# A change to a kernel

A Trainium2 kernel in raw Bass. Each change is traced through the code before it is run; then its result is given, and at the end why.

## The inputs

The reference program's inputs, by name, type and shape:

~~~text
x: float32 [2, 1024, 256]
ctx_1024: float32 [2, 77, 256]
g_xattn: float32 [2]
g_ffn: float32 [2]
L0_xattn_Wq: float32 [256, 256]
L0_xattn_Wk: float32 [256, 256]
L0_xattn_Wv: float32 [256, 256]
L0_xattn_lambda_q1: float32 [8]
L0_xattn_lambda_q2: float32 [8]
L0_xattn_lambda_k1: float32 [8]
L0_xattn_lambda_k2: float32 [8]
L0_ffn_W1: float32 [256, 64]
L0_ffn_b1: float32 [64]
L0_ffn_W2: float32 [64, 8]
L0_ffn_b2: float32 [8]
L0_ffn_Wa: float32 [8, 256, 1024]
L0_ffn_Wb: float32 [8, 1024, 256]
L1_xattn_Wq: float32 [256, 256]
L1_xattn_bq: float32 [256]
L1_xattn_Wo: float32 [256, 256]
L1_xattn_bo: float32 [256]
L1_ffn_w_gate: int32 [768, 256]
L1_ffn_w_up: int32 [768, 256]
L1_ffn_w_down: int32 [256, 768]
~~~

## The kernel

This version passes the check below. Parts that the changes do not touch are left out, as marked.

~~~python
from contextlib import ExitStack
import concourse.bass as bass
from concourse import mybir
F32 = mybir.dt.float32
F32R = mybir.dt.float32r
I32 = mybir.dt.int32
U32 = mybir.dt.uint32
ALU = mybir.AluOpType
ACT = mybir.ActivationFunctionType
AX_X = mybir.AxisListType.X
P = 128
B, T, D, S = 2, 1024, 256, 77
NT = 512
J = B * T // NT
TT = NT // P
KC = D // P
G = D // 32
HEADS = (32, 16)
NS = tuple(h // G for h in HEADS)
DV = 16
SCALE = (8 ** -0.5, 16 ** -0.5)
LAMBDA_INIT = 0.8
EPS = 1e-5
NZ, TOPK, RH, FF = 8, 3, 64, 1024
FC = FF // P
Z = B * TOPK
HID = 768
HC = HID // P
DEQ = 1.0 / 127.0
ATT0, FFN0, ATT1, FFN1 = range(4)
SMALL = 13
LAG = 2
ROWS = 96
WIDE = 64
BOTH = (0, 1, 6, 7)
def weave(main, side):
    out = []
    for n, step in enumerate(main):
        out.append(step)
        out += side.get(n, [])
    return out
def spread(side, steps, first, last):
    for i, s in enumerate(steps):
        side.setdefault(first + i * (last - first) // len(steps), []).append(s)
def attention_tile(a, j, side, fillers, left):
    out, gaps = [], {}
    def gap(u):
        gaps.setdefault(u, []).append(len(out))
    for u in range(HEADS[a] // 2):
        out.append(("attend", a, j, u))
        gap(u)
        if u % 2:
            if left:
                done = left.pop(0)
                out.append(("values",) + done)
                gap(u)
                out.append(("outputs",) + done)
                if done[2] % 2:
                    out.append(("mix", a, done[1], done[2] // 2))
                gap(u)
            left.append((a, j, u // 2))
        out += side.get(u, [])
    at = {}
    for filler, first, last in fillers:
        places = [g for u in range(first, last) for g in gaps[u]]
        for i, step in enumerate(filler):
            at.setdefault(places[i * len(places) // len(filler)], []).append(step)
    whole = list(at.get(0, []))
    for i, step in enumerate(out):
        whole.append(step)
        whole += at.get(i + 1, [])
    return whole
def attention_end(left):
    out = []
    while left:
        done = left.pop(0)
        out += [("values",) + done, ("outputs",) + done]
        if done[2] % 2:
            out.append(("mix", done[0], done[1], done[2] // 2))
    return out
def plan():
    def units(a):
        return 8 if a == 0 else 4
    def maxima(a, j, c):
        half = units(a) // 2
        return [("max", a, j, t, c * half + u) for t in range(TT) for u in range(half)]
    def norm(stage, j):
        return [("stats", stage, j, t) for t in range(TT)] + [("norm", stage, j)]
    def norm_in(side, at, stage, j, gap, turn_gap):
        for i, step in enumerate(norm(stage, j)):
            side.setdefault(at + i // 2, []).append(step)
        side.setdefault(at + 2 + gap, []).append(("scale", stage, j))
        side.setdefault(at + 2 + gap + turn_gap, []).append(("turn", stage, j))
    def keys(a, first, last):
        return [("keys", a, i) for i in range(first, last)]
    def moves(a, j):
        return [("q_move", a, j, c) for c in range(KC)]
    steps = norm(ATT0, 0) + [("weights_split", 1), ("weights_split", 0), ("scale", ATT0, 0), ("turn", ATT0, 0)]
    steps += keys(0, 0, 1) + [("query", 0, 0)] + moves(0, 0) + norm(ATT0, 1) + keys(0, 1, 3) + [("heads", 0, 0)]
    first, second = maxima(0, 0, 0), maxima(0, 0, 1)
    steps += [("scale", ATT0, 1)] + first[:6] + [("turn", ATT0, 1)] + first[6:] + [("coefficients",)] + keys(0, 3, 5)
    steps += [("negmax", 0, 0, 0), ("query", 0, 1), ("q_move", 0, 1, 0)] + second[:10]
    left = []
    for j in range(J):
        side = {}
# ... lines 106 to 108 left out
        if j + 1 < J:
            fillers.append((maxima(0, j + 1, 0), 6, 12))
            side.setdefault(12, []).append(("negmax", 0, j + 1, 0))
            side.setdefault(6 if j else 3, []).append(("q_move", 0, j + 1, 1))
            if j == 0:
                side.setdefault(12, []).append(("heads", 0, 1))
# ... lines 115 to 118 left out
        if j:
            norm_in(side, 4, FFN0, j - 1, 2, 2)
            side.setdefault(9, []).append(("residual", j - 1))
        if j + 2 < J:
            norm_in(side, 8, ATT0, j + 2, 2, 2)
            side.setdefault(15, []).extend([("query", 0, j + 2), ("q_move", 0, j + 2, 0)])
        if j == 2:
            side.setdefault(12, []).append(("route", 0, 0))
            side.setdefault(13, []).extend([("route", 0, 1), ("zone_load", 0)])
            side.setdefault(5, []).append(("wo_split",))
        if j == 3:
# ... lines 130 to 133 left out
    side = {}
    per = 2 * FC
    for z in range(Z - 1):
        for f in range(FC):
            side.setdefault(per * z + FC + f + LAG, []).append(("zone_split", z + 1, f))
        if z + 2 < Z:
            side.setdefault(per * z + FC + FC - 1 + LAG, []).extend([("zone_load", z + 2), ("zone_load2", z + 2)])
    for f in range(FC // 2, FC):
        side.setdefault(f - FC // 2, []).append(("zone_split", 0, f))
    side.setdefault(1, []).extend(norm(FFN0, 3))
    side.setdefault(3, []).append(("scale", FFN0, 3))
    side.setdefault(5, []).extend([("turn", FFN0, 3), ("residual", 3)])
    side.setdefault(12, []).append(("route", 1, 0))
    side.setdefault(13, []).append(("route", 1, 1))
    for j in range(3):
        end = per * (TOPK * (j // 2) + TOPK - 1) + FC * (j % 2 + 1) - 1
        side.setdefault(end + LAG, []).append(("evac", FFN0, j))
        side.setdefault(end + LAG + 1, []).append(("out", FFN0, j))
    b1 = per * TOPK
    norm_in(side, b1 + 2, ATT1, 0, 1, 2)
    side.setdefault(b1 + 9, []).extend([("query", 1, 0)] + moves(1, 0))
    norm_in(side, b1 + 8, ATT1, 1, 1, 2)
    side.setdefault(b1 + 16, []).extend([("query", 1, 1)] + moves(1, 1))
    for j in range(2):
        for c in range(KC):
            at = b1 + 14 + 14 * j + 7 * c
            spread(side, maxima(1, j, c), at, at + 6)
            side.setdefault(at + 7, []).append(("negmax", 1, j, c))
    side.setdefault(b1 + 43, []).extend(norm(ATT1, 2))
    side.setdefault(b1 + 45, []).append(("scale", ATT1, 2))
    side.setdefault(b1 + 47, []).append(("turn", ATT1, 2))
    steps += weave([("zone", s) for s in range(per * Z)], side)
    steps += [("zone_end",), ("evac", FFN0, 3), ("query", 1, 2), ("out", FFN0, 3)]
    for j in range(J):
        side, fillers = {}, []
        if j == 0:
            side.setdefault(0, []).extend(norm(ATT1, 3))
            side.setdefault(5, []).extend([("ffn_load", 0), ("ffn_load", 1)])
            side.setdefault(2, []).append(("scale", ATT1, 3))
            side.setdefault(4, []).append(("turn", ATT1, 3))
            side.setdefault(3, []).append(("q_move", 1, 2, 0))
            side.setdefault(7, []).append(("q_move", 1, 2, 1))
        if j == 1:
            side.setdefault(1, []).append(("ffn_split", 0, 0))
            side.setdefault(3, []).append(("ffn_split", 0, 1))
            side.setdefault(4, []).append(("ffn_load", 2))
            side.setdefault(5, []).append(("query", 1, 3))
            side.setdefault(6, []).extend([("q_move", 1, 3, 0), ("ffn_split", 1, 0)])
            side.setdefault(7, []).append(("ffn_split", 1, 1))
            fillers += [(maxima(1, 2, 0), 0, 3), (maxima(1, 2, 1), 4, 7)]
            side.setdefault(4, []).append(("negmax", 1, 2, 0))
            side.setdefault(7, []).append(("negmax", 1, 2, 1))
        if j == 2:
            side.setdefault(0, []).append(("q_move", 1, 3, 1))
            side.setdefault(1, []).append(("ffn_split", 2, 0))
            side.setdefault(3, []).append(("ffn_split", 2, 1))
            fillers += [(maxima(1, 3, 0), 1, 5), (maxima(1, 3, 1), 5, 8)]
            side.setdefault(5, []).append(("negmax", 1, 3, 0))
        if j == 3:
            side.setdefault(0, []).append(("negmax", 1, 3, 1))
        if j:
            side.setdefault(5, []).append(("turn_mix", j - 1))
            side.setdefault(7, []).append(("project", j - 1))
        if j > 1:
            norm_in(side, 0, FFN1, j - 2, 1, 1)
        steps += attention_tile(1, j, side, fillers, left)
    steps += attention_end(left)
    steps += norm(FFN1, 2)
    side = {0: [("scale", FFN1, 2)], 1: [("turn", FFN1, 2)], 3: [("turn_mix", 3)], 5: [("project", 3)],
            6: norm(FFN1, 3), 8: [("scale", FFN1, 3)], 10: [("turn", FFN1, 3)]}
    for j in range(J - 1):
        side.setdefault(HC * (j + 1) - 1 + LAG, []).append(("evac", FFN1, j))
        side.setdefault(HC * (j + 1) + LAG, []).append(("out", FFN1, j))
    steps += weave([("gated", s) for s in range(HC * J)], side)
    steps += [("gated_end",), ("evac", FFN1, 3), ("out", FFN1, 3)]
    return steps
def slots_of(step):
    kind = step[0]
    n = {"turn": KC, "query": KC, "max": 1, "negmax": 1, "route": 1, "out": 2, "turn_mix": KC,
         "project": 2, "keys": 1}.get(kind, 0)
    return [step + (i,) for i in range(n)]
def flamingo(nc, x, ctx_t, g_x, g_f, wq0, wk0, wv0, lq1, lq2, lk1, lk2, w1, b1, w2, b2, wa, wb,
             wq1, bq, bq_c, bq_g, wo, bo, wg, wu, wd, ident_in, pick_in, out):
    PLAN = plan()
    order, aux, seen = {}, {}, {}
    home, uses, turn_now, banks, lent = {}, [0, 0, 0], 0, 3, []
    for step in PLAN:
        order[step] = seen.get(step[0], 0)
        seen[step[0]] = order[step] + 1
        if step[0] in ("zone", "gated"):
            banks = 2
        elif step == ("attend", 1, 0, 0):
# ... lines 226 to 234 left out
    before = {key for step in PLAN[:first_zone] for key in slots_of(step)}
    LENT = [[key for key in lent if key in before], [key for key in lent if key not in before]]
    ctx = ExitStack()
    with ctx:
        top = [16512]
        def at(name, shape, dt, offset):
            return nc.alloc_sbuf_tensor_at(name, shape, dt, offset=offset)
        def place(name, shape, dt):
            n = 4
            for s in shape[1:]:
                n *= s
            t = at(name, shape, dt, top[0])
            top[0] += -(-n // 32) * 32
            return t
        X = place("X", [P, J * TT, D], F32)
        XN = place("XN", [P, TT, D], F32)
        XH = place("XH", [P, J, KC, NT], F32R)
        XL = place("XL", [P, J, KC, NT], F32R)
        QH = place("QH", [P, KC, NT], F32R)
        QL = place("QL", [P, KC, NT], F32R)
        QG = [place(f"QG{i}", [P, G, NT], F32R) for i in range(2)]
# ... lines 256 to 259 left out
        KALL = [KA0, KA1]
        KA = [k[:, 0:B * h * S].rearrange("p (b h n) -> p b h n", b=B, h=h) for k, h in zip(KALL, HEADS)]
        KT1 = place("KT1", [P, G, B * S], F32R)
        VALL = [place(f"V{a}", [P, B * D // DV * (DV + 1) + 32 - DV - 1], F32) for a in range(2)]
        V = [v[:, 0:B * D // DV * (DV + 1)].rearrange("p (b h d) -> p b h d", b=B, h=D // DV) for v in VALL]
        p_at = top[0]
        PB = [place(f"PB{i}", [P, 2, NT], F32) for i in range(2)]
        o_at = top[0]
        O = [place(f"O{i}", [P, 8, TT, 32], F32) for i in range(2)]
        MIX = place("MIX", [P, TT, D], F32)
        YS = place("YS", [P, KC, NT], F32)
# ... lines 271 to 275 left out
        NM = place("NM", [P, 2, TT, HEADS[0]], F32)
        NMT = place("NMT", [32 + HEADS[0] // 2, NT], F32R)
        ident = place("ident", [P, P], F32)
        pick = place("pick", [P, sum(NS)], F32)
        BOG = place("BOG", [P, D], F32)
        CF = place("CF", [P, HEADS[0]], F32)
        TG = place("TG", [P, 5], F32)
        GIN = place("GIN", [P, 4], F32)
        LAM2 = place("LAM2", [P, 6], F32)
        BQC = place("BQC", [P, KC], F32)
        BQD = place("BQD", [P, G], F32)
        ST = place("ST", [P, TT, 6], F32)
        MV = place("MV", [P, TT, 2], F32)
        RSTD = place("RSTD", [P, 4, TT], F32)
        AB = place("AB", [P, 2, TT], F32)
        NHALF = place("NHALF", [P, TT], F32)
        RZ = place("RZ", [P, 2, 8, TT], F32)
        POOLED = place("POOLED", [P, KC, J], F32)
        RHID = place("RHID", [RH, 2], F32)
# ... lines 295 to 298 left out
        RT = place("RT", [P, 6, 8], F32)
        RI = place("RI", [P, B, 8], U32)
        WK = place("WK", [P, B, TOPK], F32)
        big = top[0]
        WSA = place("WSA", [P, KC, FF], F32)
        WSB = place("WSB", [P, FC, D], F32)
        split_at = top[0]
        WAH = place("WAH", [P, KC, FF], F32R)
        WAL = place("WAL", [P, KC, FF], F32R)
        WBH = place("WBH", [P, FC, D], F32R)
        WBL = place("WBL", [P, FC, D], F32R)
# ... lines 310 to 313 left out
        WDH = place("WDH", [P, KC, G, 3, 32], F32R)
        WDL = place("WDL", [P, KC, G, 3, 32], F32R)
        WVH = place("WVH", [P, KC, D], F32R)
        WVL = place("WVL", [P, KC, D], F32R)
        CH = place("CH", [P, KC, B * S], F32R)
        CL = place("CL", [P, KC, B * S], F32R)
        CR = place("CR", [P, KC, B * S], F32)
        WOR = place("WOR", [P, KC, D], F32)
        assert top[0] <= pb3_at, top[0]
        top[0] = big
        WKR = place("WKR", [P, KC, D], F32)
        WVR = place("WVR", [P, KC, D], F32)
        WQR = place("WQR", [P, KC, D], F32)
        WQ1R = place("WQ1R", [P, KC, D], F32)
        BQR = place("BQR", [P, D], F32)
        BOR = place("BOR", [P, D], F32)
        LAM = place("LAM", [P, 4, 8], F32)
        pb_at = split_at - 8 * NT
        assert top[0] <= pb_at
        KT = [KT0, KT1]
        ka_end = ka_at + 4 * (B * HEADS[1] * S + WIDE)
        PB2 = [[at(f"PB0{i}", [P, 2, NT], F32, o) for i, o in enumerate((pb_at, pb3_at))],
               [at(f"PB1{i}", [P, 2, NT], F32, ka_end + 8 * NT * i) for i in range(2)]]
        WOH = at("WOH", [P, KC, D], F32R, wq_at)
        WOL = at("WOL", [P, KC, D], F32R, wq_at + 2048)
        HH = [at(f"HH{i}", [P, NT], F32R, p_at + 2048 * i) for i in range(2)]
        HL = [at(f"HL{i}", [P, NT], F32R, p_at + 4096 + 2048 * i) for i in range(2)]
        HF = [at(f"HF{i}", [P, NT], F32, ka_at + 4 * (B * HEADS[1] * S + WIDE) + 2048 * i) for i in range(2)]
        SG = [at(f"SG{i}", [P, NT], F32, qg1_at + 2048 * i) for i in range(2)]
        top[0] = big
        WI = [place(f"WI{i}", [P, KC * HID], I32) for i in range(2)]
        WGH = place("WGH", [P, KC, HID], F32R)
        WGL = place("WGL", [P, KC, HID], F32R)
        WUH = place("WUH", [P, KC, HID], F32R)
        WUL = place("WUL", [P, KC, HID], F32R)
        WNH = place("WNH", [P, HC, D], F32R)
        WNL = place("WNL", [P, HC, D], F32R)
        assert top[0] <= 229368, top[0]
        SC = ctx.enter_context(nc.psum_tensor("SC", [P, 2, 2, NT], F32))
        PV = ctx.enter_context(nc.psum_tensor("PV", [P, 2, NT], F32))
        AUX = ctx.enter_context(nc.psum_tensor("AUX", [P, 2, NT], F32))
        def sem(name):
            return ctx.enter_context(nc.semaphore(name))
# ... lines 357 to 372 left out
        var_ready, rstd_ready, xn_ready = sem("var_ready"), sem("rstd_ready"), sem("xn_ready")
# ... lines 374 to 376 left out
        pv_set, pb_set = sem("pv_set"), sem("pb_set")
        rz_ready, mixed, mix_hi = sem("rz_ready"), sem("mixed"), sem("mix_hi")
        r_max, r_exp, r_done = sem("r_max"), sem("r_exp"), sem("r_done")
        h_ready, act_done, hl_ready, y_done, ys_ready = (sem(n) for n in ("h_ready", "act_done", "hl_ready", "y_done", "ys_ready"))
# ... lines 381 to 386 left out
        def filled(eng, key):
            eng.wait_ge(aux_ready, aux[key] + 1)
        def used(eng, key):
            eng.wait_ge(aux_free[home[key][0]], home[key][1] + 1)
        def query_moved(eng, n, c):
            eng.wait_ge(q_moved[n % 2][c], 16 * sum(6 if m in BOTH else 12 for m in range(n % 2, n + 1, 2)))
            if n in BOTH:
                eng.wait_ge(pool_moved[n][c], 16 * 6)
        def ffn_half(i, h):
            n = KC if i < 2 else HC
            rows = slice(n // 2 * h, n // 2 * (h + 1))
            return (((WGH, WGL), (WUH, WUL), (WNH, WNL))[i],
                    WI[i % 2][:, :].rearrange("p (c n) -> p c n", c=n)[:, rows, :], rows)
        def bank(key):
            n = home[key][0]
            return AUX[:, n, :] if n < 2 else PV[:, 1, :]
        def frees(key):
            return aux_free[home[key][0]]
        units = [HEADS[a] // 2 for a in range(2)]
        def unit(a, j, u):
            return (J * units[0] if a else 0) + units[a] * j + u
        def probs(n):
            return PB[n % 4] if n % 4 < 2 else PB2[0 if n < A0_UNITS else 1][n % 4 - 2]
        def oct_of(a, j, o):
            return unit(a, j, 0) // 4 + o
        A0_UNITS, ALL_UNITS = unit(1, 0, 0), unit(1, J, 0)
        PER = 2 * FC
        ZSTEPS, GSTEPS = PER * Z, HC * J
        NORMS = [s for s in PLAN if s[0] == "norm"]
        OUTS = [s for s in PLAN if s[0] == "out"]
        EVACS = [s for s in PLAN if s[0] == "evac"]
        def zone_end_of(j):
            return PER * (TOPK * (j // 2) + TOPK - 1) + FC * (j % 2 + 1)
        block = ctx.enter_context(nc.Block())
        @block.sync
        def _(sp):
            def chunks(ap):
                return ap.rearrange("(c p) n -> p c n", p=P)
# ... lines 425 to 433 left out
            for step in PLAN:
                kind = step[0]
                if kind == "q_move":
                    _, a, j, c = step
                    n = J * a + j
# ... lines 439 to 467 left out
                elif kind == "zone_load2":
                    z = step[1]
                    if z == 0:
                        sp.wait_ge(pv_done, A0_UNITS // 2)
                    second = wb[bass.ds(e, 1)].rearrange("a (f p) n -> p (a f) n", p=P)
                    sp.dma_start(WSB[:, FC // 2:FC, :], second[:, FC // 2:FC, :]).then_inc(late_in, 16)
                elif kind == "ffn_load":
                    i = step[1]
                    sp.wait_ge(y_done, ZSTEPS)
                    sp.wait_ge(zsplit_done, FC * Z)
                    if i == 2:
                        sp.wait_ge(fsplit_done, 2)
                    dst = WI[i % 2][:, :].rearrange("p (c n) -> p c n", c=HC if i == 2 else KC)
                    sp.dma_start(dst, chunks((wg, wu, wd)[i])).then_inc(ffn_in[i], 16)
                elif kind == "out" and step[1] == FFN1:
                    j = step[2]
                    for i in range(2):
# ... lines 485 to 488 left out
        def _(pool):
            def spread_row(ap):
                return ap.rearrange("(a n) -> a n", a=1).to_broadcast([P, ap.shape[0]])
# ... lines 492 to 500 left out
            def lo_part(dst, raw, hi):
                return pool.tensor_tensor(dst, raw, hi.bitcast(F32), ALU.subtract)
            pool.memset(NHALF[:, :], -0.5).then_inc(pool_set, 1)
            for v in VALL:
                pool.memset(v[:, :], 0.0).then_inc(pool_set, 1)
            pool.wait_ge(pool_set, 3)
# ... lines 507 to 517 left out
            for step in PLAN:
                kind = step[0]
                if kind == "norm":
                    n = order[step]
                    pool.wait_ge(var_ready, n + 1)
                    pool.tensor_tensor(RSTD[:, 1, :], RSTD[:, 0, :], NHALF[:, :], ALU.pow).then_inc(pool_step, 1)
                    chain += 1
                    pool.wait_ge(pool_step, chain)
                    pool.tensor_tensor(RSTD[:, 3, :], RSTD[:, 2, :], RSTD[:, 1, :], ALU.mult).then_inc(rstd_ready, 1)
                elif kind == "residual":
                    j = step[1]
                    pool.wait_ge(gates_done, 1)
                    pool.wait_ge(xn_ready, order["norm", FFN0, j] + 1)
                    pool.tensor_scalar(AB[:, 0, :], RSTD[:, 1, :], TG[:, 2:3], 1.0, ALU.mult, ALU.add).then_inc(pool_step, 1)
                    pool.tensor_scalar(AB[:, 1, :], RSTD[:, 3, :], TG[:, 2:3], 1.0, ALU.mult, ALU.mult).then_inc(pool_step, 1)
# ... lines 533 to 539 left out
                            chain += 1
                    ins.then_inc(added, 1)
                elif kind == "q_move" and J * step[1] + step[2] in BOTH:
                    _, a, j, c = step
                    n = J * a + j
                    if n >= 2:
                        pool.wait_ge(sc_ready, unit((n - 2) // J, (n - 2) % J, 0) + units[(n - 2) // J] * (c + 1) // KC)
                    used(pool, ("query", a, j, c))
                    for r in range(2, 4):
                        for q, src in enumerate((QH, QL, QH)):
                            pool.dma_start(QG[n % 2][32 * q:32 * q + 32, 4 * c + r, :].bitcast(F32),
                                           src[32 * r:32 * r + 32, c, :].bitcast(F32)).then_inc(pool_moved[n][c], 16)
                elif kind == "weights_split" and step[1] == 2:
                    pool.wait_ge(split_hi, 5)
                    lo_part(WQ1L[:, :, :], WQ1R[:, :, :], WQ1H[:, :, :]).then_inc(split1_done, 1)
                    pool.wait_ge(split_hi, 6)
                    for c in range(KC):
                        lo_part(WDL[:, c, :, :, :],
                                WQ1R[:, c, :].rearrange("p (g r) -> p g r", r=32).unsqueeze(2).to_broadcast([P, G, 3, 32]),
                                WDH[:, c, :, :, :]).then_inc(split1_done, 1)
                elif kind == "weights_split" and step[1] == 0:
                    for dst, src in small:
                        pool.dma_start(dst, src).then_inc(small_in, 16)
                    pool.wait_ge(rstd_ready, 1)
                    for buffer in PB + PB2[0]:
                        pool.memset(buffer[64:P, :, :], 0.0).then_inc(pb_set, 1)
                    pool.wait_ge(pb_set, 4)
                elif kind == "mix":
                    _, a, j, o = step
                    n = oct_of(a, j, o)
                    part = O[n % 2]
                    rz = RZ[:, n % 2, :, :]
                    xj = X[:, TT * j:TT * (j + 1), :]
                    pool.wait_ge(rz_ready, n + 1)
                    if a == 1:
                        if o == 0:
                            pool.tensor_tensor(xj, xj, BOG[:, :].unsqueeze(1).to_broadcast([P, TT, D]),
                                               ALU.add).then_inc(pool_step, 1)
                            chain += 1
                            if j:
                                filled(pool, ("turn_mix", j - 1, KC - 1))
                        pool.wait_ge(pool_step, chain)
                        pool.tensor_tensor(MIX[:, :, P * o:P * (o + 1)].rearrange("p t (h d) -> p h t d", d=DV),
                                           part[:, :, :, 0:DV], rz.unsqueeze(3).to_broadcast([P, 8, TT, DV]),
                                           ALU.mult).then_inc(mixed, 1)
                        continue
                    pool.tensor_tensor(rz, rz, CF[:, 0:8].unsqueeze(2).to_broadcast([P, 8, TT]), ALU.mult).then_inc(pool_step, 1)
                    chain += 1
                    pool.wait_ge(pool_step, chain)
                    pool.tensor_tensor(part[:, :, :, 0:DV], part[:, :, :, 0:DV],
                                       rz.unsqueeze(3).to_broadcast([P, 8, TT, DV]), ALU.mult).then_inc(pool_step, 1)
                    chain += 1
                    pool.wait_ge(pool_step, chain)
                    xo = xj[:, :, 64 * o:64 * (o + 1)].rearrange("p t (h d) -> p h t d", d=DV)
                    pairs = part[:, :, :, 0:DV].rearrange("p (h two) t d -> p h two t d", two=2)
# ... lines 595 to 599 left out
        def _(act):
            copy, ident_f = ACT.Copy, ACT.Identity
            def dup_hi(raw):
                act.activation(WDH[:, :, :, :, :].rearrange("p c g q r -> p (c g) q r"),
                               raw[:, :, :].rearrange("p c (g r) -> p (c g) r", r=32).unsqueeze(2)
                               .to_broadcast([P, KC * G, 3, 32]), copy).then_inc(split_hi, 1)
            for dst, src in ((ident, ident_in), (pick, pick_in)):
                act.dma_start(dst[:, :], src).then_inc(const_in, 16)
            def gated_hi(s):
                act.wait_ge(hf_ready, s + 1)
                if s >= 2:
                    act.wait_ge(gy_done, s - 1)
                act.activation(HH[s % 2][:, :], HF[s % 2][:, :], copy).then_inc(ghh_ready, 1)
            for step in PLAN:
                kind = step[0]
# ... lines 615 to 622 left out
                elif kind == "weights_split":
# ... lines 624 to 626 left out
                    act.activation(WVH[:, :, :], WVR[:, :, :], copy).then_inc(split_hi, 1)
                elif kind == "turn":
                    _, stage, j = step
                    for c in range(KC):
                        filled(act, step + (c,))
                        pooled = {"accum_out": POOLED[:, c, j:j + 1]} if stage == FFN0 else {}
                        act.activation(XH[:, j, c, :], bank(step + (c,)), copy, **pooled).then_inc(hi_ready, 1)
                elif kind == "scale":
                    _, stage, j = step
                    n = order[step]
                    act.wait_ge(rstd_ready, n + 1)
                    if n:
                        filled(act, ("turn",) + NORMS[n - 1][1:] + (KC - 1,))
                    for t in range(TT):
                        ins = act.activation(XN[:, t, :], X[:, TT * j + t, :], ident_f, scale=RSTD[:, 1, t:t + 1],
                                             bias=RSTD[:, 3, t:t + 1])
                    ins.then_inc(xn_ready, 1)
# ... lines 644 to 666 left out
                    if n:
                        for c in range(KC):
                            query_moved(act, n - 1, c)
                    for c in range(KC):
                        filled(act, step + (c,))
                        bias = {} if a == 0 else {"bias": BQC[:, c:c + 1]}
                        act.activation(QH[:, c, :], bank(step + (c,)), ident_f if a else copy, **bias).then_inc(qh_ready, 1)
                elif kind == "negmax":
                    _, a, j, c = step
                    n = J * a + j
                    filled(act, step + (0,))
                    if n:
                        for g in range(G // KC * c, G // KC * (c + 1)):
                            act.wait_ge(m_moved[(n - 1) % 2][g], 16 * ((n - 1) // 2 + 1))
                    n_heads = HEADS[a] // KC
                    act.activation(NMT[32 * c:32 * c + n_heads, :], bank(step + (0,))[0:n_heads, :], copy).then_inc(frees(step + (0,)), 1)
                elif kind == "attend":
                    _, a, j, u = step
                    n = unit(a, j, u)
                    if n == A0_UNITS:
                        filled(act, ("out", FFN0, J - 1, 1))
                    act.wait_ge(sc_ready, n + 1)
                    if n == 0:
                        act.wait_ge(pb_set, 4)
                    if n >= 4:
                        act.wait_ge(pv_done, (n - 4) // 2 + 1)
                    if a == 1 and n < A0_UNITS + 4:
                        act.wait_ge(y_done, ZSTEPS)
                    act.activation(probs(n)[0:S, :, :], SC[0:S, n % 2, :, :], ACT.Exp, scale=SCALE[a]).then_inc(exp_done, 1)
                elif kind == "wo_split":
                    act.wait_ge(wo_in, 32)
                    filled(act, ("query", 0, J - 1, KC - 1))
                    act.activation(WOH[:, :, :], WOR[:, :, :], copy).then_inc(wo_hi, 1)
                elif kind == "route" and step[2] == 0:
                    b = step[1]
                    key = step + (0,)
                    filled(act, key)
                    act.activation(RHID[:, b:b + 1], bank(key)[0:RH, 0:1], ACT.Tanh, bias=B1[:, :],
                                   scale=1.0 / T).then_inc(frees(key), 1)
                elif kind == "route":
                    b = step[1]
                    act.wait_ge(r_max, b + 1)
                    act.activation(RT[:, 3, :], RT[:, 0, :], ACT.Exp, bias=RT[:, 2, 0:1],
                                   accum_out=RT[:, 2, 1:2]).then_inc(r_exp, 1)
                elif kind == "zone_split":
                    _, z, f = step
                    act.wait_ge(zone_in, 32 * (z + 1))
                    if f >= FC // 2:
                        act.wait_ge(late_in, 16 * (z + 1))
                    if z:
                        act.wait_ge(y_done, PER * (z - 1) + FC + f + 1)
                    else:
                        filled(act, ("keys", 1, 4, 0))
                        act.wait_ge(ka_ready, 2)
                        act.wait_ge(wo_done, 1)
                    act.activation(WAH[:, :, P * f:P * (f + 1)], WSA[:, :, P * f:P * (f + 1)], copy).then_inc(zsplit_hi, 1)
                    act.activation(WBH[:, f, :], WSB[:, f, :], copy,
                                   scale=WK[:, z // TOPK, z % TOPK:z % TOPK + 1]).then_inc(zsplit_hi, 1)
                elif kind == "zone":
                    s = step[1]
                    act.wait_ge(h_ready, s + 1)
                    if s >= 2:
                        act.wait_ge(hl_ready, s - 1)
                    else:
                        act.wait_ge(sc_ready, A0_UNITS)
                    act.activation(HF[s % 2][:, :], PV[:, s % 2, :], ACT.Gelu_apprx_tanh)
                    if s >= 2:
                        act.wait_ge(y_done, s - 1)
                    else:
                        act.wait_ge(pv_done, A0_UNITS // 2)
                    act.activation(HH[s % 2][:, :], PV[:, s % 2, :], ACT.Gelu_apprx_tanh).then_inc(act_done, 1)
                elif kind == "zone_end":
                    act.wait_ge(r_done, B)
                    act.activation(RT[:, 3, 0:1], RT[:, 3, 0:1], ACT.Exp)
                elif kind == "evac":
# ... lines 742 to 745 left out
                    if stage == FFN0:
                        act.wait_ge(y_done, zone_end_of(j))
                    for c in range(KC):
                        if stage == FFN1:
                            act.wait_ge(gy_done if c else gy_half, HC * (j + 1) if c else j + 1)
                        if stage == FFN0:
                            ins = act.activation(YS[:, c, :], SC[:, j % 2, c, :], copy)
                        else:
                            ins = act.activation(YS[:, c, :], PV[:, c, :], copy, scale=TG[:, 4:5])
                    ins.then_inc(ys_ready, 1)
                elif kind == "turn_mix":
                    for c in range(KC):
                        filled(act, step + (c,))
                        act.activation(XH[:, step[1], c, :], bank(step + (c,)), copy).then_inc(mix_hi, 1)
                elif kind == "ffn_split":
                    _, i, h = step
                    act.wait_ge(ffn_in[i], 16)
                    dst, src, rows = ffn_half(i, h)
                    act.activation(dst[0][:, rows, :], src, copy).then_inc(fsplit_hi, 1)
                elif kind == "gated":
                    s = step[1]
# ... lines 767 to 769 left out
                    else:
                        act.wait_ge(sc_ready, ALL_UNITS)
                    act.activation(SG[s % 2][:, :], SC[:, s % 2, 0, :], ACT.Silu, scale=DEQ).then_inc(silu_done, 1)
                    if s:
                        gated_hi(s - 1)
# ... lines 775 to 777 left out
        def _(dve):
# ... lines 779 to 781 left out
            def link(ins):
                chain[0] += 1
                ins.then_inc(dve_step, 1)
                dve.wait_ge(dve_step, chain[0])
            def lo_part(dst, raw, hi):
                return dve.tensor_tensor(dst, raw, hi.bitcast(F32), ALU.subtract)
            def dup_lo(raw):
                for c in range(KC):
                    ins = lo_part(WDL[:, c, :, :, :],
                                  raw[:, c, :].rearrange("p (g r) -> p g r", r=32).unsqueeze(2).to_broadcast([P, G, 3, 32]),
                                  WDH[:, c, :, :, :])
                return ins
# ... lines 794 to 807 left out
            def keys_by_head(a, b):
                if b == 0:
                    dve.memset(KALL[a][:, B * HEADS[a] * S:B * HEADS[a] * S + WIDE].bitcast(F32), 0.0)
                for s in range(NS[a]):
                    dst = KA[a][:, b, :, :].rearrange("p (g s) n -> p g s n", s=NS[a])[:, :, s, :]
                    col = s + (NS[0] if a else 0)
                    ins = dve.tensor_scalar(dst, KT[a][:, :, b * S:(b + 1) * S].bitcast(F32),
                                            pick[:, col:col + 1], None, ALU.mult)
                ins.then_inc(ka_ready, 1)
            for step in PLAN:
# ... lines 818 to 828 left out
                elif kind == "stats":
                    _, stage, j, t = step
                    if t == 0:
# ... lines 832 to 835 left out
                        else:
                            for i in range(2):
                                used(dve, ("out", FFN0, j, i) if stage == ATT1 else ("project", j, i))
                    ins = dve.bn_stats(ST[:, t, :], X[:, TT * j + t, :])
                    if t == TT - 1:
                        ins.then_inc(stats_done, 1)
                elif kind == "norm":
                    _, stage, j = step
                    n = order[step]
# ... lines 845 to 851 left out
                    dve.tensor_scalar(RSTD[:, 0, :], MV[:, :, 1], EPS, None, ALU.add).then_inc(var_ready, 1)
                elif kind == "turn":
                    _, stage, j = step
                    for c in range(KC):
# ... lines 856 to 858 left out
                elif kind == "keys" and step[2] < 3:
                    _, a, i = step
                    low = slice(64, ROWS)
                    key = step + (0,)
                    groups = range(3 * i, min(3 * i + 3, G))
# ... lines 864 to 891 left out
                elif kind == "heads":
# ... lines 893 to 898 left out
                    else:
                        dve.wait_ge(sc_ready, A0_UNITS)
                    keys_by_head(a, b)
                elif kind == "query":
# ... lines 903 to 956 left out
                elif kind == "zone_split":
                    _, z, f = step
                    cols = slice(P * f, P * (f + 1))
                    dve.wait_ge(zsplit_hi, 2 * (FC * z + f) + 1)
                    lo_part(WAL[:, :, cols], WSA[:, :, cols], WAH[:, :, cols])
                    dve.wait_ge(zsplit_hi, 2 * (FC * z + f) + 2)
                    if z == 0 and f == FC // 2:
                        dve.wait_ge(pv_done, A0_UNITS // 2)
                    dve.scalar_tensor_tensor(WBL[:, f, :], WSB[:, f, :], WK[:, z // TOPK, z % TOPK:z % TOPK + 1],
                                             WBH[:, f, :].bitcast(F32), ALU.mult, ALU.subtract).then_inc(zsplit_done, 1)
                elif kind == "zone":
                    s = step[1]
                    dve.wait_ge(act_done, s + 1)
                    if s >= 2:
                        dve.wait_ge(y_done, s - 1)
                    else:
                        dve.wait_ge(pv_done, A0_UNITS // 2)
                    lo_part(HL[s % 2][:, :], HF[s % 2][:, :], HH[s % 2][:, :]).then_inc(hl_ready, 1)
                elif kind == "out":
                    _, stage, j = step
# ... lines 977 to 989 left out
                elif kind == "project":
                    j = step[1]
                    for i in range(2):
# ... lines 993 to 995 left out
                        dve.scalar_tensor_tensor(xi, bank(key).rearrange("p (t d) -> p t d", t=2), TG[:, 1:2], xi,
                                                 ALU.mult, ALU.add).then_inc(frees(key), 1)
                elif kind == "ffn_split":
                    _, i, h = step
                    dve.wait_ge(fsplit_hi, 2 * i + h + 1)
                    dst, src, rows = ffn_half(i, h)
                    lo_part(dst[1][:, rows, :], src, dst[0][:, rows, :]).then_inc(fsplit_done, 1)
                elif kind in ("gated", "gated_end"):
                    s = step[1] if kind == "gated" else GSTEPS
# ... lines 1005 to 1012 left out
                    if s:
                        dve.wait_ge(ghh_ready, s)
                        if s >= 3:
                            dve.wait_ge(gy_done, s - 2)
                        lo_part(HL[(s - 1) % 2][:, :], HF[(s - 1) % 2][:, :], HH[(s - 1) % 2][:, :]).then_inc(ghl_ready, 1)
        @block.tensor
        def _(pe):
            def fill(key):
                n, earlier = home[key]
                if earlier:
                    pe.wait_ge(aux_free[n], earlier)
                if key == LENT[0][0]:
                    pe.wait_ge(pv_set, 1)
                if key == LENT[1][0]:
                    pe.wait_ge(act_done, ZSTEPS)
                return bank(key)
            def product(ps, terms, start=True, stop=True):
                passes = [p for lh, ll, rh, rl in terms for p in ((lh, rh), (lh, rl), (ll, rh))]
                for i, (lhs, rhs) in enumerate(passes):
                    ins = pe.matmul(ps, lhs, rhs, start=start and i == 0, stop=stop and i == len(passes) - 1)
                return ins
            def attend_values(a, j, k):
                q = unit(a, j, 0) // 2 + k
                pe.wait_ge(exp_done, 2 * q + 2)
                if q == 0:
                    pe.wait_ge(pv_set, 1)
                if q >= 1:
                    pe.wait_ge(pv_out, q)
                rows = slice(0, P) if a == 0 else slice(0, S)
                for i in range(2):
                    p = probs(2 * q + i)[rows, :, :].rearrange("s i (t q r) -> s i t q r", t=TT, r=32)
                    for n in range(1 if a == 0 else 2):
                        heads = slice(0, 2) if a == 0 else slice(n, n + 1)
                        at_v = (j // 2 * (D // DV) + (2 * k + i if a == 0 else 4 * k + 2 * i + n)) * (DV + 1)
                        v = VALL[a][rows, at_v:at_v + 32]
                        at_h = P * (2 * i + n)
                        for r in range(4):
                            ins = pe.matmul(PV[32 * r:32 * r + 32, 0, at_h:at_h + P * (heads.stop - heads.start)], v,
                                            p[:, heads, :, r, :], start=True, stop=True)
                ins.then_inc(pv_done, 1)
            def zone_out(s):
                z, nt, f = s // PER, s % PER // FC, s % FC
                pe.wait_ge(hl_ready, s + 1)
                first, last = z % TOPK == 0 and f == 0, z % TOPK == TOPK - 1 and f == FC - 1
                if first and z:
                    pe.wait_ge(ys_ready, nt + 1)
                for c in range(KC):
                    cols = slice(P * c, P * (c + 1))
                    ins = product(SC[:, nt, c, :], [(WBH[:, f, cols], WBL[:, f, cols], HH[s % 2][:, :], HL[s % 2][:, :])],
                                  start=first, stop=last)
                ins.then_inc(y_done, 1)
            def gated_out(s):
                j, f = divmod(s, HC)
                pe.wait_ge(ghl_ready, s + 1)
                if f == 0:
                    if j:
                        pe.wait_ge(ys_ready, J + j)
                    else:
                        pe.wait_ge(fsplit_done, 6)
                        pe.wait_ge(pv_out, ALL_UNITS // 2)
                        used(pe, LENT[1][-1])
                for c in range(KC):
                    cols = slice(P * c, P * (c + 1))
                    ins = product(PV[:, c, :], [(WNH[:, f, cols], WNL[:, f, cols], HH[s % 2][:, :], HL[s % 2][:, :])],
                                  start=f == 0, stop=f == HC - 1)
                    if c == 0 and f == HC - 1:
# ... lines 1079 to 1081 left out
            for step in PLAN:
                kind = step[0]
                if kind == "turn":
                    pe.wait_ge(xn_ready, order[step] + 1)
                    for c in range(KC):
# ... lines 1087 to 1090 left out
                elif kind == "keys":
# ... lines 1092 to 1103 left out
                    else:
                        vh, vl = (WVH, WVL) if a == 0 else (WQ1H, WQ1L)
                        cols = slice((i - 3) * S, (i - 2) * S)
                        ins = product(ps[0:S, 0:D], [(CH[:, c, cols], CL[:, c, cols], vh[:, c, :], vl[:, c, :])
                                                     for c in range(KC)])
                    ins.then_inc(aux_ready, 1)
                elif kind == "query":
                    _, a, j = step
                    for c in range(KC):
                        used(pe, ("turn", ATT1 if a else ATT0, j, c))
                    wh, wl = (WQ1H, WQ1L) if a else (WQ0H, WQ0L)
                    if a == 0:
                        pe.wait_ge(split_done, 2)
                    for c in range(KC):
                        cols = slice(P * c, P * (c + 1))
                        product(fill(step + (c,)), [(wh[:, k, cols], wl[:, k, cols], XH[:, j, k, :], XL[:, j, k, :])
                                                    for k in range(KC)]).then_inc(aux_ready, 1)
# ... lines 1121 to 1145 left out
                elif kind == "attend":
                    _, a, j, u = step
                    n, m = unit(a, j, u), J * a + j
                    if 2 * u % NS[a] == 0:
                        pe.wait_ge(m_moved[m % 2][2 * u // NS[a]], 16 * (m // 2 + 1))
                    if a == 1 and n < A0_UNITS + 2:
                        pe.wait_ge(ys_ready, 3 + n - A0_UNITS)
                    if n >= 2:
                        pe.wait_ge(exp_done, n - 1)
# ... lines 1155 to 1164 left out
                elif kind == "route" and step[2] == 0:
# ... lines 1166 to 1170 left out
                    for c in range(KC):
                        used(pe, ("turn", FFN0, 2 * b + 1, c))
                    for i, (c, j) in enumerate(cols):
                        ins = pe.matmul(ps[0:RH, 0:1], W1[:, c, :], POOLED[:, c, j:j + 1], start=i == 0, stop=i == len(cols) - 1)
# ... lines 1175 to 1180 left out
                elif kind == "zone":
# ... lines 1182 to 1184 left out
                    if z % TOPK == 0 and f == 0:
                        for c in range(KC):
                            used(pe, ("turn", FFN0, j, c))
                    if nt == 0:
                        pe.wait_ge(zsplit_done, FC * z + f + 1)
                    if s >= 2:
                        pe.wait_ge(act_done, s - 1)
                    else:
                        pe.wait_ge(pv_out, A0_UNITS // 2)
                        used(pe, LENT[0][-1])
                    cols = slice(P * f, P * (f + 1))
                    product(PV[:, s % 2, :], [(WAH[:, c, cols], WAL[:, c, cols], XH[:, j, c, :], XL[:, j, c, :])
                                              for c in range(KC)]).then_inc(h_ready, 1)
                    if s >= LAG:
                        zone_out(s - LAG)
                elif kind == "zone_end":
                    for s in range(ZSTEPS - LAG, ZSTEPS):
                        zone_out(s)
                elif kind == "out":
# ... lines 1204 to 1252 left out
def kernel(**inputs):
# ... lines 1254 to 1267 left out
    arrays = {
# ... lines 1269 to 1278 left out
        "bq_c": bq.reshape(KC, P).T, "bq_g": np.tile(bq.reshape(G, 32).T, (3, 1)),
# ... lines 1280 to 1286 left out
    for name, a in arrays.items():
        a = np.ascontiguousarray(a)
        fed[f"in_{name}"] = a
        args.append(nc.dram_tensor(f"in_{name}", a.shape, mybir.dt.from_np(a.dtype), kind="ExternalInput").ap())
    args.append(nc.dram_tensor("out_x", tiles.shape, F32, kind="ExternalOutput").ap())
# ... lines 1292 to 1296 left out
~~~

## The check

Each version is built for the chip and then run in the instruction-level simulator with its race detector on. The run must end, and the outputs must be finite and agree with the reference within bounds. A version can fail by a data race, a semaphore race, a deadlock, NaN or inf, wrong values, a read of memory that it has not written, or a refusal by the build. The simulator fills memory that was never written with NaN and refuses most reads of bytes that still belong to an earlier tile. The race detector takes semaphore waits and drains, with what follows from them, as order. Queue order serves between TensorE's matmuls and transposes, except in the row-tile case below; on another engine it does not order a compute instruction's write after an earlier compute instruction's read, whatever the distance. It also counts as data races, when nothing orders them, two engines on one PSUM bank and 32-partition quadrant, reads included; two matmuls from different row tiles of one tiling mode into one bank and quadrant; and two Pool instructions in which different Q7 cores both read or both write the same 16 partitions, the cores being counted from each operand's start partition. A wait on an engine's compute instruction covers its earlier compute instructions. Most reads of SBUF or PSUM bytes last written under another tensor's name are refused, padding included.

## Change 1, to the kernel above

~~~diff
--- before.py
+++ after.py
@@ -168,34 +168,30 @@
         side, fillers = {}, []
         if j == 0:
             side.setdefault(0, []).extend(norm(ATT1, 3))
-            side.setdefault(5, []).extend([("ffn_load", 0), ("ffn_load", 1)])
-            side.setdefault(2, []).append(("scale", ATT1, 3))
-            side.setdefault(4, []).append(("turn", ATT1, 3))
-            side.setdefault(3, []).append(("q_move", 1, 2, 0))
-            side.setdefault(7, []).append(("q_move", 1, 2, 1))
+            side.setdefault(0, []).extend([("ffn_load", 0), ("ffn_load", 1)])
+            side.setdefault(3, []).extend([("scale", ATT1, 3), ("q_move", 1, 2, 0), ("ffn_split", 0, 0)])
+            side.setdefault(5, []).extend([("turn", ATT1, 3), ("ffn_split", 0, 1), ("ffn_load", 2)])
+            side.setdefault(7, []).extend([("q_move", 1, 2, 1), ("ffn_split", 1, 0)])
         if j == 1:
-            side.setdefault(1, []).append(("ffn_split", 0, 0))
-            side.setdefault(3, []).append(("ffn_split", 0, 1))
-            side.setdefault(4, []).append(("ffn_load", 2))
+            side.setdefault(2, []).append(("ffn_split", 1, 1))
             side.setdefault(5, []).append(("query", 1, 3))
-            side.setdefault(6, []).extend([("q_move", 1, 3, 0), ("ffn_split", 1, 0)])
-            side.setdefault(7, []).append(("ffn_split", 1, 1))
+            side.setdefault(6, []).append(("q_move", 1, 3, 0))
             fillers += [(maxima(1, 2, 0), 0, 3), (maxima(1, 2, 1), 4, 7)]
             side.setdefault(4, []).append(("negmax", 1, 2, 0))
             side.setdefault(7, []).append(("negmax", 1, 2, 1))
         if j == 2:
             side.setdefault(0, []).append(("q_move", 1, 3, 1))
-            side.setdefault(1, []).append(("ffn_split", 2, 0))
-            side.setdefault(3, []).append(("ffn_split", 2, 1))
             fillers += [(maxima(1, 3, 0), 1, 5), (maxima(1, 3, 1), 5, 8)]
             side.setdefault(5, []).append(("negmax", 1, 3, 0))
         if j == 3:
             side.setdefault(0, []).append(("negmax", 1, 3, 1))
+            side.setdefault(2, []).append(("ffn_split", 2, 0))
+            side.setdefault(4, []).append(("ffn_split", 2, 1))
         if j:
             side.setdefault(5, []).append(("turn_mix", j - 1))
             side.setdefault(7, []).append(("project", j - 1))
         if j > 1:
-            norm_in(side, 0, FFN1, j - 2, 1, 1)
+            norm_in(side, 0, FFN1, j - 2, 1, 3)
         steps += attention_tile(1, j, side, fillers, left)
     steps += attention_end(left)
     steps += norm(FFN1, 2)
@@ -564,6 +560,16 @@
                     for buffer in PB + PB2[0]:
                         pool.memset(buffer[64:P, :, :], 0.0).then_inc(pb_set, 1)
                     pool.wait_ge(pb_set, 4)
+                elif kind == "zone_end":
+                    pool.wait_ge(rstd_ready, sum(NORMS.index(s) < NORMS.index(("norm", ATT1, 3)) for s in NORMS))
+                    pool.wait_ge(hl_ready, ZSTEPS)
+                    pool.memset(PB2[1][1][64:P, :, :], 0.0).then_inc(pb_set, 1)
+                    pool.memset(PB2[1][0][64:P, :, :], 0.0).then_inc(pb_set, 1)
+                    for s in range(2):
+                        pool.wait_ge(y_done, ZSTEPS - 1 + s)
+                        pool.memset(PB[0][64:P, s, :], 0.0).then_inc(pb_set, 1)
+                        pool.memset(PB[1][64:P, s, :], 0.0).then_inc(pb_set, 1)
+                    pool.wait_ge(pb_set, 10)
                 elif kind == "mix":
                     _, a, j, o = step
                     n = oct_of(a, j, o)
@@ -691,7 +697,7 @@
                     if n >= 4:
                         act.wait_ge(pv_done, (n - 4) // 2 + 1)
                     if a == 1 and n < A0_UNITS + 4:
-                        act.wait_ge(y_done, ZSTEPS)
+                        act.wait_ge(pb_set, (9, 10, 10, 10)[n - A0_UNITS])
                     act.activation(probs(n)[0:S, :, :], SC[0:S, n % 2, :, :], ACT.Exp, scale=SCALE[a]).then_inc(exp_done, 1)
                 elif kind == "wo_split":
                     act.wait_ge(wo_in, 32)
@@ -1038,13 +1044,12 @@
                     pe.wait_ge(pv_set, 1)
                 if q >= 1:
                     pe.wait_ge(pv_out, q)
-                rows = slice(0, P) if a == 0 else slice(0, S)
                 for i in range(2):
-                    p = probs(2 * q + i)[rows, :, :].rearrange("s i (t q r) -> s i t q r", t=TT, r=32)
+                    p = probs(2 * q + i)[:, :, :].rearrange("s i (t q r) -> s i t q r", t=TT, r=32)
                     for n in range(1 if a == 0 else 2):
                         heads = slice(0, 2) if a == 0 else slice(n, n + 1)
                         at_v = (j // 2 * (D // DV) + (2 * k + i if a == 0 else 4 * k + 2 * i + n)) * (DV + 1)
-                        v = VALL[a][rows, at_v:at_v + 32]
+                        v = VALL[a][:, at_v:at_v + 32]
                         at_h = P * (2 * i + n)
                         for r in range(4):
                             ins = pe.matmul(PV[32 * r:32 * r + 32, 0, at_h:at_h + P * (heads.stop - heads.start)], v,
~~~

### Trace

1. Hunks.
- Plan: `ffn_load` 0 and 1 move to j=0 slot 0, `ffn_load` 2 to j=0 slot 5. Splits (0,0), (0,1), (1,0) move to j=0, (1,1) to j=1, (2,0) and (2,1) to j=3. `scale`/`turn` ATT1 3 move to slots 3 and 5. The FFN1 turn gap goes from 1 to 3. Touches WI, WGH..WNL, `ffn_in`, `fsplit_hi`, `fsplit_done` and the aux order.
- Pool: a new `zone_end` step with six memsets of partitions 64:128 of PB2[1][1], PB2[1][0], PB[0], PB[1]. `pb_set` goes from 4 to 10.
- ACT: the first four a=1 exps wait on `pb_set` 9, 10, 10, 10 instead of `y_done` ZSTEPS.
- PE: `attend_values` reads all 128 partitions of probs and VALL for a=1 too.

2. Layout. A PB tile is 2×512×4 = 4096 bytes per partition.
- `HH[i]` is at `p_at + 2048*i`, so HH0 = PB[0][:,0] and HH1 = PB[0][:,1].
- `HL[i]` is at `p_at + 4096 + 2048*i`, so HL0 = PB[1][:,0] and HL1 = PB[1][:,1].
- `HF[i]` is at `ka_end + 2048*i`, so both HF tiles lie inside PB2[1][0].
- PB2[1][1] is at ka_end+4096, inside the region of KA0.
- ZSTEPS = 16×6 = 96 and A0_UNITS = 64. Units 64, 65, 66, 67 use PB[0], PB[1], PB2[1][0], PB2[1][1].

3. Does every byte that the widened matmul reads get written under the PB name? The memsets cover 64:128 of both halves of all four tiles. The exp `probs(n)[0:S, :, :]` covers 0:77. The union is 0:128. VALL[1] is zeroed whole by `pool.memset(v[:, :], 0.0)` at the start. Rows 77:128 give 0×0, so the sums are unchanged, provided V rows above 77 stay finite. The writes of V are left out. The matmul waits on `exp_done` 2q+2, which follows the `pb_set` waits, so it sees the memsets.

4. Memsets against the last readers in the zone phase.
- PB2[1][0]: the last HF reader is DVE `lo_part(HL, HF, HH)` at s=95, which increments `hl_ready` to 96. `pool.wait_ge(hl_ready, ZSTEPS)` orders it, and also the ACT write of HF through `act_done`.
- PB2[1][1]: the KA0 readers are the a=0 score matmuls. Zone s=0 on ACT waited on `sc_ready` A0_UNITS, and that order carries through `act_done` and `hl_ready`.
- Half s=0: HH0 and HL0 are last read by `zone_out(94)`, which makes `y_done` 95. The wait is ZSTEPS−1+0 = 95.
- Half s=1: `zone_out(95)` makes 96, and the wait is 96. Each wait matches its reader.

5. `pb_set` counts. The start gives 4. Then PB2[1][1] gives 5, PB2[1][0] 6, PB[0] half 0 gives 7, PB[1] half 0 gives 8, PB[0] half 1 gives 9 and PB[1] half 1 gives 10. Unit 64 writes PB[0] and needs increments 7 and 9; it waits for 9. Unit 65 needs 10 and waits for 10. Increment 9 is issued after `y_done` reaches 96, so the removed `y_done` wait is still implied. Can different increments meet the wait at 9? All come from Pool. The Trainium skill, GPSIMD Engine Reference, states that an instruction completes when all eight cores are done. Each core takes the instructions in turn, and the check lets a wait on a compute instruction cover the engine's earlier compute instructions. Value 9 means the fifth new memset.

6. Pool neighbours, with Q7 cores counted from the operand's start partition. A memset starting at partition 64 puts core 0 on partitions 64–79. A full-height operand puts core 4 there. The rule counts both-write or both-read on the same 16 partitions, so unordered full-height Pool writes next to these memsets are the suspicion. The same GPSIMD page warns that consecutive Pool instructions are no barrier between cores.
- After: `pool.wait_ge(pb_set, 10)` closes this side.
- Among the memsets: all start at 64, so the core mapping is the same.
- Before: which Pool instruction precedes them? In the zone weave, Pool runs the norms FFN0 3, `residual` 3 (slot 5), and the norms ATT1 0, 1, 2 (slots b1+4, b1+10, b1+43). `q_move` is on Pool only for n in (0, 1, 6, 7); n=4 and 5 are not.
- The last one is `norm` ATT1 2, which ends with `.then_inc(rstd_ready, 1)`.

7. Count for the new `rstd_ready` wait. It equals the index of (`norm`, ATT1, 3) in NORMS. Before it come ATT0 0–3 (4), FFN0 0–3 (4) and ATT1 0–2 (3), so 11. `norm(ATT1, 3)` is at j=0 slot 0, after `zone_end`, and the FFN1 norms start at j=2. The wait for 11 is the completion of norm ATT1 2, which covers the earlier Pool compute instructions. It is reachable, and it closes the "before" side. The a=0 `mix` steps left at the end of attention lie before it as well.

8. Early `ffn_load`. WI0 and WI1 take 6144 bytes each from `big`. WSA is 8192 bytes, so they overlay WSA and part of WSB. `pb_at = split_at - 4096` lies at big+12288, past them. `sp.wait_ge(y_done, ZSTEPS)` and `sp.wait_ge(zsplit_done, FC * Z)` stay and order the DMA after the last readers. Does the SP queue block something that the zone needs? Every SP step for the zone is earlier in the plan, and `zone_end` precedes j=0.

9. Splits.
- The plan order is (0,0), (0,1), (1,0), (1,1), (2,0), (2,1), so `fsplit_hi` 1..6 matches `2 * i + h + 1`.
- `ffn_load` 2 overwrites WI0 and waits on `fsplit_done` 2. That comes from DVE split (0,1), placed just before it in slot 5, and through `fsplit_hi` it covers the ACT reads. `q_move` (1,2,·) is split between Pool and SP and sits behind only satisfiable waits.
- WGH starts at big+12288 and overlays part of WSB and of WAH. The ACT write follows `ffn_in[0]`, which follows `y_done` 96. WUH (big+24576) follows `ffn_in[1]` in the same way.
- WNH and WNL are written at j=3, later than before. `gated_out` waits on `fsplit_done` 6.
- WGH also covers `pb_at`, which is PB2[0][0]. a=1 uses PB2[1], so there is no conflict.

10. Norm sequence: does a reorder break RSTD or XN reuse?
- j=0: norm ATT1 3 at slot 0, scale at 3, turn at 5, and its query at j=1 slot 5.
- `norm_in(side, 0, FFN1, j-2, 1, 3)` gives norm at slot 2, scale at 3 and turn at 6.
- The next norm comes in the next tile, or after `attention_end`, so the order norm, scale, turn never interleaves. The scale waits `filled(act, ("turn",) + NORMS[n - 1]...)` on a turn that is earlier in the plan.
- Turn FFN1 j−2 writes XH[j−2]. `project` j−2 ran in the previous tile, and `turn_mix` j−1 at slot 5 writes a different index.
- The aux bank assignment is derived from the plan; those lines are left out.

11. Later reuse. The gated phase writes HH, HL and HF under their own names again. The final `attend_values` reads are now 128 rows high, but they are the same instructions under the same semaphores. The matmul keeps K ≤ 128 and one row tile from partition 0, the form already used for a=0, and it is legal.

12. Weighing. No fault follows from the printed lines. The riskiest new access is the Pool memset of PB[0] and PB[1] over HH1 and HL1, closed by `pool.wait_ge(y_done, ZSTEPS - 1 + s)`. Its core offset against the neighbouring Pool writes is closed by the `rstd_ready` 11 wait and by `pool.wait_ge(pb_set, 10)`. Some risk remains in the unprinted tensors placed near `ka_end` and in the aux order. The forecast is a pass.

Verdict before the run: it passes the check (chance of passing: 77 in 100).

### Result

The version passed the check.

## Why change 1 passed

A near version read memory that it had not written, or went out of bounds:

~~~text
RuntimeError: Attempt to read data for sbuf tensor PB0_62 (id: 19) accessed memory that's potentially conflicting with
  - HH0_126 (line 237, 
~~~

From that version to this one:

~~~diff
--- before.py
+++ after.py
@@ -568,6 +568,6 @@
                     for s in range(2):
                         pool.wait_ge(y_done, ZSTEPS - 1 + s)
-                        pool.memset(HH[s][64:P, :].bitcast(F32), 0.0).then_inc(pb_set, 1)
-                        pool.memset(HL[s][64:P, :].bitcast(F32), 0.0).then_inc(pb_set, 1)
+                        pool.memset(PB[0][64:P, s, :], 0.0).then_inc(pb_set, 1)
+                        pool.memset(PB[1][64:P, s, :], 0.0).then_inc(pb_set, 1)
                     pool.wait_ge(pb_set, 10)
                 elif kind == "mix":
~~~

The easiest place to break is the widened read `probs(2 * q + i)[:, :, :]`. For a=1 it now covers partitions 77:128, which the exp (`[0:S, :, :]`, S = 77) never writes. HH0 and HH1 sit at `p_at` and `p_at + 2048`, on the halves of PB[0]; HL0 and HL1 sit on PB[1]. After the zone phase those bytes were last written as HH and HL.

The deciding rule comes from the check: most reads of bytes last written under another tensor's name are refused. `pool.memset(PB[0][64:P, s, :], 0.0)` and its PB[1] twin satisfy it, since 64:128 and 0:77 together cover all 128 partitions under the PB names.

The near version zeroed the same addresses as `HH[s][64:P, :]` and `HL[s][64:P, :]`, so rows 77:128 of PB[0] still belonged to HH. The message names PB0_62 against HH0_126. It does not name the reader; likely it is the first a=1 `attend_values` matmul, reading unit 64. In the kernel before the change, `rows = slice(0, S)` kept a=1 off those rows.

Both versions write the same zeros to the same bytes, so the refusal concerns naming only; on the chip neither was run. Ordering rests on `pool.wait_ge(y_done, ZSTEPS - 1 + s)`, values 95 and 96.

The trace in hindsight. Step 3 decided it: it checked coverage under the PB name, exactly where the near version failed. Steps 4, 5 and 7 recount correctly (95, 96; 5 to 10; 11).

Step 9 says "`q_move` (1,2,·) is split between Pool and SP and sits behind only satisfiable waits"; the rest of SP's `q_move` branch is left out, so its waits were unshown. Step 8's "Every SP step for the zone is earlier" holds.

Resting on left-out lines: step 2 and 4 (PB2[1][1] inside KA0, whose placement is unprinted), step 3 (V writes), step 10 (aux order). The pass settles these doubts for the simulator only.

To carry over. When a read is widened over a buffer that shares its address with another tensor, list the added partitions and confirm that their last write before the read uses the name being read, ordered after the other tensor's last reader.
